# Image patch embedding, decayed attention, and routed plus shared experts

A Trainium2 kernel in raw Bass, and a series of changes to it. Each change is traced through the code, then its result is given.

The tensor engine convolves image patches in four groups, and a software-pipelined loop of `LAST` = 21 iterations carries 16 token tiles through normalisation, multi-head attention with decay, and top-2 routing. The vector and scalar engines evacuate eight named PSUM banks, Pool scatters routed rows into the DRAM buffer `buf`, and the sync engine loads inputs, weights and expert rows. A second loop of `NB` = 17 trips runs the experts, one trip holding overflow blocks, and writes results back to `buf`. Shared-expert pairs run partly inside the first loop, as listed in `SHARED`, and partly after the expert loop from `LATE` on. Every hand-over between engines goes by explicit semaphore counts, awaited before the consumer or the next writer.

## The inputs

The reference program's inputs, by name, type and shape:

~~~text
x: float32 [128, 64, 64, 3]
L0_tok_conv_w: float32 [16, 16, 15, 128]
L0_tok_conv_b: float32 [128]
L0_tok_gamma: float32 [128]
L0_tok_beta: float32 [128]
L0_tok_dense_w: float32 [128, 128]
L0_tok_dense_b: float32 [128]
L0_attn_wq: float32 [128, 128]
L0_attn_bq: float32 [128]
L0_attn_wk: float32 [128, 128]
L0_attn_bk: float32 [128]
L0_attn_wv: float32 [128, 128]
L0_attn_bv: float32 [128]
L0_attn_wg: float32 [128, 128]
L0_attn_bg: float32 [128]
L0_ffn_gate_w: float32 [64, 128]
L0_ffn_w1: float32 [64, 128, 64]
L0_ffn_w3: float32 [64, 128, 64]
L0_ffn_w2: float32 [64, 64, 128]
L0_ffn_sw1: float32 [128, 128]
L0_ffn_sw3: float32 [128, 128]
L0_ffn_sw2: float32 [128, 128]
~~~

## The kernel

This version passes the check below. Parts that the changes do not touch are left out, as marked.

~~~python
from contextlib import ExitStack
import numpy as np
import concourse.bass as bass
from concourse import mybir
F32 = mybir.dt.float32
BF16 = mybir.dt.bfloat16
I32 = mybir.dt.int32
U32 = mybir.dt.uint32
ALU = mybir.AluOpType
ACT = mybir.ActivationFunctionType
AX = mybir.AxisListType
P = 128
IMAGES, SIDE, CH = 128, 64, 3
PATCH = 16
GRID = SIDE // PATCH
T = GRID * GRID
TOKENS = IMAGES * T
NT = TOKENS // P
TG = 4
NG = NT // TG
GN = TG * P
TS = 2
NS = NT // TS
LATE = 6
GB = IMAGES // NG
KP = PATCH * PATCH * CH
NCH = KP // P
NL = 3
HC = NCH // NL
EDGE = PATCH * CH
HEADS = 8
HD = P // HEADS
QM = 4
NE = 64
TOPK = 2
CAP = 256
HID = 64
BLK = 128
EG = 4
NEG = NE // EG
NOV = 32
BIG = 1 << 20
LN_TOK, LN = 1e-3, 1e-5
ROUTE_SCALE = 2.5
ROWS = NE * CAP + NOV * BLK
assert (TOKENS * TOPK) // (BLK + 1) < NOV
def constants():
    ident = np.eye(P, dtype=np.float32)
    center = ident - np.float32(1.0 / P)
    gam = (1.0 - 2.0 ** (-5.0 - np.arange(HEADS, dtype=np.float32))).astype(np.float32)
    j, i = np.arange(P)[:, None], np.arange(P)[None, :]
    keep = (j // T == i // T) & (j >= i)
    decay = np.zeros((P, HEADS, P), np.float32)
    for h in range(HEADS):
        decay[:, h] = np.where(keep, gam[h] ** np.maximum(j - i, 0).astype(np.float32), 0.0)
# ... lines 56 to 62 left out
NC_CONST = 3 * P + 2 * NE + QM + HEADS * P
def tower(nc, xp, xe, wp, we, sq, w13, w2, vecs, rows, cst, out):
    ctx = ExitStack()
    with ctx:
        def sb(name, shape, dt=F32):
            return ctx.enter_context(nc.sbuf_tensor(name, shape, dt))
        def sem(name):
            return ctx.enter_context(nc.semaphore(name))
        buf = nc.dram_tensor("expert_rows", (ROWS, P), F32, kind="Internal").ap()
        C = sb("C", [P, NC_CONST])
# ... lines 73 to 79 left out
        V = sb("V", [P, 5])
        conv_b, gamma, beta, bq, bk = (V[:, n:n + 1] for n in range(5))
        R = sb("R", [P, 3 * P])
        vg_bias, dense_bias = R[:, 0:2 * P], R[:, 2 * P:3 * P]
        SQ = sb("SQ", [P, 8 * P + NE])
# ... lines 85 to 87 left out
        WP = sb("WP", [P, NL, 5, HC, P])
        W = sb("W", [P, NCH, P])
        WE = sb("WE", [2 * EDGE, 2, P])
        gdw = sb("gdw", [P, P])
        WD = sb("WD", [P, P])
# ... lines 93 to 98 left out
        FILLR = 16
        fill = sb("fill", [P, FILLR, P])
        XR = 8
        X = sb("X", [P, 2, NCH, GN])
        XE = sb("XE", [2 * EDGE, 2, 2, GN])
# ... lines 104 to 111 left out
        xnT = sb("xnT", [P, 2, P])
        qm = sb("qm", [P, 2, QM, P])
        kT = sb("kT", [P, 2, 2, P])
        vg = sb("vg", [P, 4, 2 * P])
        ST = sb("ST", [P, 2, HEADS, P])
# ... lines 117 to 124 left out
        OH = sb("OH", [P, 4, TOPK, NE], BF16)
# ... lines 126 to 133 left out
        NW = 6
        NY = 4
# ... lines 136 to 157 left out
        bank = [ctx.enter_context(nc.psum_tensor(f"bank{n}", [P, 512], F32)) for n in range(8)]
        CONV, A, TR, QK, VG, S0, S1, O = bank
        XT = A, S1
        GU = bank[2:4]
        Y = bank[4:6]
        SH1, SH3 = CONV[:, 0:TS * P], CONV[:, TS * P:2 * TS * P]
        c_in, decay_in, v_in, r_in, sq_in, we_in = (sem(n) for n in (
            "c_in", "decay_in", "v_in", "r_in", "sq_in", "we_in"))
        wp_in = [sem(f"wp_in{n}") for n in range(NL)]
        x_in = [[sem(f"x_in{n}_{part}") for part in range(NL + 1)] for n in range(2)]
        filled_tile, filled, pr_zeroed = sem("filled_tile"), sem("filled"), sem("pr_zeroed")
        spare_filled = sem("spare_filled")
# ... lines 170 to 175 left out
        xn_ready, xnT_ps, xnT_ready = sem("xn_ready"), sem("xnT_ps"), sem("xnT_ready")
        qk_ps, vg_ps, qk_ready, vg_ready, g_ready = (sem(n) for n in (
            "qk_ps", "vg_ps", "qk_ready", "vg_ready", "g_ready"))
        s_ps, st_ready, av_ps, av_read, h2stat, r3_ready, h2_ready = (sem(n) for n in (
            "s_ps", "st_ready", "av_ps", "av_read", "h2stat", "r3_ready", "h2_ready"))
        xf_ready, x2T_ps, x2T_ready, lg_ps, th_ready, oh_ready = (sem(n) for n in (
            "xf_ready", "x2T_ps", "x2T_ready", "lg_ps", "th_ready", "oh_ready"))
# ... lines 183 to 187 left out
        xb_in = [sem(f"xb_in{n}") for n in range(NW + 1)]
        ew_in = [sem(f"ew_in{n}") for n in range(NW + 1)]
        xbT_ps, xbT_ready, gu_ps, gs_ready, hT_ready, ey_ps, ys_ready = (sem(n) for n in (
            "xbT_ps", "xbT_ready", "gu_ps", "gs_ready", "hT_ready", "ey_ps", "ys_ready"))
        put, put_over = [sem(f"put{n}") for n in range(NY)], sem("put_over")
        sh_ps, shg_ready, shT_ready, so_ps, so_ready = (sem(n) for n in (
            "sh_ps", "shg_ready", "shT_ready", "so_ps", "so_ready"))
        pr_in = [sem(f"pr_in{n}") for n in range(NS)]
        fin_ready, stored = sem("fin_ready"), sem("stored")
        block = ctx.enter_context(nc.Block())
        NB = NEG + 1
        OVER = NEG - NY
        def group(i):
            return i if i < OVER else i - 1
        def loaded(i):
            return (NW, EG) if i == OVER else (group(i) % NW, group(i) // NW + 1)
        def run_before(g):
            return g + 1 if g < OVER else g + 2
        def stores(i):
            return sum(j != OVER for j in range(i % NY, min(i, NB), NY))
        MORE = NOV // EG - 1
        LAST = NT + 5
        SHARED = [TG * (NG - 1) - 1 + p for p in range(LATE)]
        assert all(i >= TS * p + TS + 3 for p, i in enumerate(SHARED)) and SHARED[-1] + 1 < LAST
        FILLS = NE * CAP // P // FILLR
        SPARES = NOV * BLK // P // FILLR
        assert FILLS * FILLR * P == NE * CAP and SPARES * FILLR * P == NOV * BLK
        def first_blocks(g):
            return buf[g * EG * CAP:(g + 1) * EG * CAP].rearrange("(e s) w -> s e w", e=EG)[0:BLK]
        @block.sync
        def _(sp):
            def load_group(g):
                if g >= 2:
                    sp.wait_ge(conv_ps, g - 1)
                for n in range(NL):
                    if g == 0:
                        sp.dma_start(WP[:, n], wp[n]).then_inc(wp_in[n], 16)
                    sp.dma_start(X[:, g % 2, n * HC:(n + 1) * HC], xp[g, :, n * HC:(n + 1) * HC]
                                 ).then_inc(x_in[g % 2][n], 16)
                sp.dma_start(XE[:, g % 2], xe[g]).then_inc(x_in[g % 2][NL], 16)
            load_group(0)
            sp.dma_start(WE[:, :, :], we.rearrange("(c k) d -> k c d", k=2 * EDGE)).then_inc(we_in, 16)
            sp.dma_start(V[:, :], vecs).then_inc(v_in, 16)
            sp.dma_start(SQ[:, :], sq).then_inc(sq_in, 16)
            sp.dma_start(C[:, 0:NC_CONST - HEADS * P], cst[:, 0:NC_CONST - HEADS * P]).then_inc(c_in, 16)
            sp.dma_start(R[:, :], rows.partition_broadcast(P)).then_inc(r_in, 16)
            load_group(1)
            sp.dma_start(decay, cst[:, NC_CONST - HEADS * P:]).then_inc(decay_in, 16)
            sp.wait_ge(filled_tile, 1)
            main = buf[0:NE * CAP].rearrange("(p r) w -> p r w", p=P)
            spare = buf[NE * CAP:].rearrange("(p r) w -> p r w", p=P)
            for n in range(FILLS):
                if n == 3:
                    load_group(2)
                sp.dma_start(main[:, n * FILLR:(n + 1) * FILLR], fill[:, :, :]).then_inc(filled, 16)
            load_group(3)
            for n in range(SPARES):
                sp.dma_start(spare[:, n * FILLR:(n + 1) * FILLR], fill[:, :, :]).then_inc(spare_filled, 16)
            def load_weights(g):
                if g >= NW:
                    sp.wait_ge(ey_ps, run_before(g - NW))
                sp.dma_start(w13s[:, g % NW], w13[g * EG:(g + 1) * EG].rearrange("e d n -> d e n")
                             ).then_inc(ew_in[g % NW], 16)
                sp.dma_start(w2s[HID:P, g % NW], w2[g * EG:(g + 1) * EG].rearrange("e d n -> d e n")
                             ).then_inc(ew_in[g % NW], 16)
            def load_rows(g):
                if g >= NW:
                    sp.wait_ge(xbT_ps, run_before(g - NW))
                sp.dma_start(xb[:, g % NW], first_blocks(g)).then_inc(xb_in[g % NW], 16)
            def load_overflow(n, e):
                row = sp.value_load(ovrow[0:1, bass.ds(n * EG + e, 1)], min_val=0,
                                    max_val=NE * CAP + (NOV - 1) * BLK)
                sp.dma_start(xb[:, NW, e], buf[bass.ds(row, BLK), :]).then_inc(xb_in[NW], 16)
                exp = sp.value_load(ovexp[0:1, bass.ds(n * EG + e, 1)], min_val=0, max_val=NE - 1)
                sp.dma_start(w13s[:, NW, e],
                             w13[bass.ds(exp, 1)].rearrange("e d n -> (e d) n")).then_inc(ew_in[NW], 16)
                sp.dma_start(w2s[HID:P, NW, e],
                             w2[bass.ds(exp, 1)].rearrange("e d n -> (e d) n")).then_inc(ew_in[NW], 16)
            def store_overflow(n, q):
                z = q % NY if q < NB else 0
                sp.wait_ge(ys_ready, q + 1)
                for e in range(EG):
                    row = sp.value_load(ovrow[0:1, bass.ds(n * EG + e, 1)], min_val=0,
                                        max_val=NE * CAP + (NOV - 1) * BLK)
                    sp.dma_start(buf[bass.ds(row, BLK), :], ys[:, z, e]).then_inc(put_over, 16)
            for q in range(NW):
                load_weights(q)
            for n in range(XR):
                sp.wait_ge(sent[n], 16 * TOPK * (NT // XR))
            for q in range(NW):
                load_rows(q)
            sp.wait_ge(list_ready, 1)
            sp.wait_ge(spare_filled, 16 * SPARES)
            for g in range(NW, NEG):
                if (g - NW) % 2 == 0 and (g - NW) // 2 < EG:
                    load_overflow(0, (g - NW) // 2)
                load_weights(g)
                load_rows(g)
            store_overflow(0, OVER)
            more = sp.value_load(ovn[0:1, 0:1], min_val=0, max_val=NOV // EG - 1)
            for n in range(MORE):
                with sp.If(more > n):
                    sp.wait_ge(ey_ps, NB + n)
                    for e in range(EG):
                        load_overflow(n + 1, e)
                    store_overflow(n + 1, NB + n)
            ov = out.rearrange("(t p) d -> p t d", p=P)
            for p in range(NS):
                sp.wait_ge(fin_ready, p + 1)
                sp.dma_start(ov[:, p * TS:(p + 1) * TS], h[:, p * TS:(p + 1) * TS]).then_inc(stored, 16)
            sp.wait_ge(stored, 16 * NS)
        @block.tensor
        def _(pe):
            def conv(g, j):
                if j % HC == 0:
                    pe.wait_ge(x_in[g % 2][j // HC], 16 * (g // 2 + 1))
                    if g == 0 and j < NCH:
                        pe.wait_ge(w_ready, j // HC + 1)
                    if g == 0 and j == NCH:
                        pe.wait_ge(we_in, 16)
                if j == 0 and g >= 1:
                    pe.wait_ge(yT_ready, g)
                if j < NCH:
                    w, x = W[:, j], X[:, g % 2, j]
                else:
                    w, x = WE[:, j - NCH], XE[:, g % 2, j - NCH]
                mm = nc.tensor.matmul(CONV[:, :], w, x, start=(j == 0), stop=(j == NCH + 1))
                if j == NCH + 1:
                    mm.then_inc(conv_ps, 1)
            def embed(t):
                pe.wait_ge(yT_ready, t // TG + 1)
                if t >= 1:
                    pe.wait_ge(h_ready, t)
                y = yT[:, t // TG % 2, t % TG * P:(t % TG + 1) * P]
                nc.tensor.transpose(A[:, 0:P], y, ident)
                nc.tensor.matmul(A[:, P:2 * P], y, WD[:, :], start=True, stop=True).then_inc(y_ps, 1)
            def turn_xn(t):
                pe.wait_ge(xn_ready, t + 1)
                if t >= 4:
                    pe.wait_ge(x2T_ready, t - 3)
                nc.tensor.transpose(TR[:, 0:P], xn[:, t % 2], ident).then_inc(xnT_ps, 1)
            def project(t):
                pe.wait_ge(xnT_ready, t + 1)
                if t >= 1:
                    pe.wait_ge(qk_ready, t)
                nc.tensor.matmul(QK[:, 0:P], wq, xnT[:, t % 2], start=True, stop=True)
                nc.tensor.matmul(QK[:, P:2 * P], wk, xnT[:, t % 2], start=True, stop=True).then_inc(qk_ps, 1)
                if t >= 1:
                    pe.wait_ge(vg_ready, t)
                nc.tensor.matmul(VG[:, 0:2 * P], xnT[:, t % 2], wvg, start=True, stop=True).then_inc(vg_ps, 1)
            def scores(t):
                pe.wait_ge(qk_ready, t + 1)
                if t >= 1:
                    pe.wait_ge(st_ready, 2 * t)
                for n, s in enumerate((S0, S1)):
                    mm = nc.tensor.matmul(s[:, :], kT[:, t % 2, n], qm[:, t % 2].rearrange("p a i -> p (a i)"),
                                          start=True, stop=True)
                mm.then_inc(s_ps, 1)
            def attend(t, n):
                if n == 0:
                    pe.wait_ge(vg_ready, t + 1)
                    if t >= 2:
                        pe.wait_ge(th_ready, t - 1)
                pe.wait_ge(st_ready, 2 * t + n + 1)
                for hh in range(n * QM, (n + 1) * QM):
                    mm = nc.tensor.matmul(O[:, hh * HD:(hh + 1) * HD], ST[:, t % 2, hh],
                                          vg[:, t % 4, hh * HD:(hh + 1) * HD], start=True, stop=True)
                if n == 1:
                    mm.then_inc(av_ps, 1)
            def places(t):
                pe.wait_ge(oh_ready, t + 1)
                if t == 0:
                    pe.wait_ge(before_ready, 1)
                    pe.wait_ge(ones_set, 1)
                if t >= 1:
                    pe.wait_ge(acc_ready, t)
                pe.wait_ge(av_read, min(t + 3, NT))
                pe.wait_ge(th_ready, t + 1)
                for k in range(TOPK):
                    mm = nc.tensor.matmul(O[:, 0:NE], before[:, :], OH[:, t % 4, k],
                                          start=(k == 0), stop=(t == 0 and k == TOPK - 1))
                if t >= 1:
                    mm = nc.tensor.matmul(O[:, 0:NE], ones[:, :], acc[:, t % 3], start=False, stop=True)
                mm.then_inc(pos_ps, 1)
            def turn_xf(t):
                pe.wait_ge(xf_ready, t + 1)
                pe.wait_ge(xnT_ready, min(t + 4, NT))
                nc.tensor.transpose(TR[:, 0:P], xrow[:, t % XR], ident).then_inc(x2T_ps, 1)
            def logits(t):
                pe.wait_ge(x2T_ready, t + 1)
                if t >= 1:
                    pe.wait_ge(pos_read, t)
                pe.wait_ge(av_read, min(t + 2, NT))
                nc.tensor.matmul(O[:, 0:NE], x2T[:, t], gw, start=True, stop=True).then_inc(lg_ps, 1)
            def shared_up(p):
                pe.wait_ge(x2T_ready, TS * (p + 1))
                if p == 0:
                    pe.wait_ge(yT_ready, NG)
                else:
                    pe.wait_ge(so_ready, p)
                x = x2T[:, p * TS:(p + 1) * TS].rearrange("p t n -> p (t n)")
                nc.tensor.matmul(SH1, s1, x, start=True, stop=True)
                nc.tensor.matmul(SH3, s3, x, start=True, stop=True).then_inc(sh_ps, 1)
            def shared_down(p):
                pe.wait_ge(shT_ready, p + 1)
                for n in range(TS):
                    mm = nc.tensor.matmul(SH1[:, n * P:(n + 1) * P], shT[:, n], s2, start=True, stop=True)
                mm.then_inc(so_ps, 1)
            for j in range(NCH + 2):
                conv(0, j)
            pe.wait_ge(c_in, 16)
            pe.wait_ge(sq_in, 16)
            pe.wait_ge(wd_in_ready, 1)
            nc.tensor.matmul(QK[:, 0:P], center, gdw[:, :], start=True, stop=True)
            nc.tensor.matmul(VG[:, 0:P], betab[:, :], dw, start=True, stop=True).then_inc(wd_ps, 1)
            pe.wait_ge(wd_ready, 1)
            pe.wait_ge(cvec_ready, 1)
            def conv_step(i, n):
                g, j = (i + 1) // TG + 1, 2 * ((i + 1) % TG) + n
                if i == 0:
                    conv(g, n)
                if g < NG:
                    conv(g, j)
            embed(0)
            for i in range(LAST):
                if 0 <= i - 2 < NT:
                    scores(i - 2)
                if 0 <= i - 4 < NT:
                    turn_xf(i - 4)
                if 0 <= i - 3 < NT:
                    attend(i - 3, 0)
                if i - 1 in SHARED:
                    shared_down(SHARED.index(i - 1))
                if 0 <= i - 1 < NT:
                    project(i - 1)
                if 0 <= i - 3 < NT:
                    attend(i - 3, 1)
                conv_step(i, 0)
                if i in SHARED:
                    shared_up(SHARED.index(i))
                if i < NT:
                    turn_xn(i)
                if 0 <= i - 5 < NT:
                    places(i - 5)
                if i + 1 < NT:
                    embed(i + 1)
                conv_step(i, 1)
                if 0 <= i - 4 < NT:
                    logits(i - 4)
            pe.wait_ge(acc_ready, NT)
            pe.wait_ge(pos_read, NT)
            nc.tensor.matmul(O[:, 0:NE], ones[:, :], acc[:, NT % 3], start=True, stop=True).then_inc(count_ps, 1)
            def turn_rows(q, u, v=0, first=False, back=2):
                if not first:
                    pe.wait_ge(xbT_ready, q - back + 1)
                for e in range(EG):
                    mm = nc.tensor.transpose(XT[u][:, e * BLK:(e + 1) * BLK], xb[:, v, e], ident)
                mm.then_inc(xbT_ps, 1)
            def gate_up(q, u, v=0, first=False, back=2):
                if not first:
                    pe.wait_ge(hT_ready, q - back + 1)
                pe.wait_ge(xbT_ready, q + 1)
                for e in range(EG):
                    mm = nc.tensor.matmul(GU[u][:, e * BLK:(e + 1) * BLK], w13s[:, v, e], xbT[:, u, e],
                                          start=True, stop=True)
                mm.then_inc(gu_ps, 1)
            def down(q, u, v=0, first=False, back=2):
                if not first:
                    pe.wait_ge(ys_ready, q - back + 1)
                pe.wait_ge(hT_ready, q + 1)
                for e in range(EG):
                    mm = nc.tensor.matmul(Y[u][:, e * P:(e + 1) * P], hT[HID:P, u, e], w2s[HID:P, v, e],
                                          start=True, stop=True)
                mm.then_inc(ey_ps, 1)
            for i in range(NB + 2):
                if i < NB:
                    v, uses = loaded(i)
                    pe.wait_ge(xb_in[v], 16 * uses)
                    turn_rows(i, i % 2, v, first=i < 2)
                if 0 <= i - 1 < NB:
                    q = i - 1
                    v, uses = loaded(q)
                    pe.wait_ge(ew_in[v], 32 * uses)
                    gate_up(q, q % 2, v, first=q < 2)
                if 0 <= i - 2 < NB:
                    down(i - 2, (i - 2) % 2, loaded(i - 2)[0], first=i - 2 < 2)
            for p in range(LATE, NS):
                shared_up(p)
                shared_down(p)
            more = pe.value_load(ovn[0:1, 0:1], min_val=0, max_val=NOV // EG - 1)
            for n in range(MORE):
                with pe.If(more > n):
                    pe.wait_ge(xb_in[NW], 16 * EG * (n + 2))
                    pe.wait_ge(ew_in[NW], 32 * EG * (n + 2))
                    turn_rows(n + NB, 0, NW, back=1)
                    gate_up(n + NB, 0, NW, back=1)
                    down(n + NB, 0, NW, back=1)
        @block.scalar
        def _(act):
            def evac_y(g):
                act.wait_ge(conv_ps, g + 1)
                if g == 0:
                    act.wait_ge(v_in, 16)
                if g >= 2:
                    act.wait_ge(y_ps, TG * (g - 1))
                nc.scalar.activation(yT[:, g % 2].rearrange("d (b p) -> d b p", p=T),
                                     CONV[:, :].rearrange("d (p b) -> d b p", p=T),
                                     ACT.Identity, bias=conv_b).then_inc(yT_ready, 1)
            def evac_xn(t):
                act.wait_ge(xnT_ps, t + 1)
                if t >= 2:
                    act.wait_ge(vg_ps, t - 1)
                nc.scalar.activation(xnT[:, t % 2], TR[:, 0:P], ACT.Copy).then_inc(xnT_ready, 1)
            def evac_qk(t):
# ... lines 502 to 505 left out
                if t >= 2:
                    act.wait_ge(s_ps, t - 1)
                for m in range(QM):
                    nc.scalar.activation(qm[:, t % 2, m], QK[:, 0:P], ACT.Identity,
                                         bias=bqm[:, m:m + 1], scale=head[:, m:m + 1])
                for n in range(2):
                    own = slice(n * P // 2, (n + 1) * P // 2)
                    ins = nc.scalar.activation(kT[own, t % 2, n], QK[own, P:2 * P], ACT.Identity, bias=bk[own])
                ins.then_inc(qk_ready, 1)
            def gates(t):
                act.wait_ge(vg_ready, t + 1)
                nc.scalar.activation(vg[:, t % 4, P:2 * P], vg[:, t % 4, P:2 * P], ACT.Silu).then_inc(g_ready, 1)
            def evac_xf(t):
                act.wait_ge(x2T_ps, t + 1)
                nc.scalar.activation(x2T[:, t], TR[:, 0:P], ACT.Copy).then_inc(x2T_ready, 1)
            def tanhs(t):
                act.wait_ge(lg_ps, t + 1)
                if t >= 2:
                    act.wait_ge(oh_ready, t - 1)
                nc.scalar.activation(th[:, t % 2], O[:, 0:NE], ACT.Tanh, scale=0.5).then_inc(th_ready, 1)
            def shared_gate(p):
                act.wait_ge(sh_ps, p + 1)
                if p >= 1:
                    act.wait_ge(shT_ready, p)
                nc.scalar.activation(shg[:, :], SH1, ACT.Silu).then_inc(shg_ready, 1)
# ... lines 531 to 547 left out
            def evac_rows(q, u, v=0, first=False, back=2):
                act.wait_ge(xbT_ps, q + 1)
                if not first:
                    act.wait_ge(gu_ps, q - back + 1)
                nc.scalar.activation(xbT[:, u].rearrange("p e s -> p (e s)"), XT[u][:, :], ACT.Copy
                                     ).then_inc(xbT_ready, 1)
            def gate(q, u, v=0, first=False, back=2):
                act.wait_ge(gu_ps, q + 1)
                if not first:
                    act.wait_ge(hT_ready, q - back + 1)
                nc.scalar.activation(gs[HID:P, u], GU[u][0:HID, :], ACT.Silu).then_inc(gs_ready, 1)
            for i in range(NB + 1):
                if i < NB:
                    evac_rows(i, i % 2, first=i < 2)
                if 0 <= i - 1 < NB:
                    gate(i - 1, (i - 1) % 2, first=i - 1 < 2)
            for p in range(LATE, NS):
                shared_gate(p)
            more = act.value_load(ovn[0:1, 0:1], min_val=0, max_val=NOV // EG - 1)
            for n in range(MORE):
                with act.If(more > n):
                    evac_rows(n + NB, 0, back=1)
                    gate(n + NB, 0, back=1)
        @block.vector
        def _(dve):
            steps = [0]
            def own(ins):
                steps[0] += 1
                ins.then_inc(dve_step, 1)
                dve.wait_ge(dve_step, steps[0])
            for n in range(NL):
                dve.wait_ge(wp_in[n], 16)
                c = slice(n * HC, (n + 1) * HC)
                own(nc.vector.tensor_tensor(W[:, c], WP[:, n, 0], WP[:, n, 1], ALU.add))
                for s in range(2, 5):
# ... lines 583 to 597 left out
            def step(ins):
                steps[0] += 1
                ins.then_inc(dve_step, 1)
                return steps[0]
# ... lines 602 to 646 left out
            def middle_steps(i):
                a, f = 0 <= i - 3 < NT, 0 <= i - 5 < NT
                t, u = i - 3, i - 5
                if a:
                    dve.wait_ge(av_ps, t + 1)
                    dve.wait_ge(g_ready, t + 1)
                    nc.vector.tensor_tensor(go[:, :], O[:, 0:P], vg[:, t % 4, P:2 * P], ALU.mult
                                            ).then_inc(av_read, 1)
                if a:
                    dve.wait_ge(av_read, t + 1)
                    nc.vector.tensor_tensor(h[:, t], h[:, t], go[:, :], ALU.add).then_inc(h2_ready, 1)
                if f:
                    dve.wait_ge(pos_ps, u + 1)
                    nc.vector.tensor_tensor(mpos[:, :, :], O[:, 0:NE].unsqueeze(1).broadcast_to([P, TOPK, NE]),
                                            OH[:, u % 4], ALU.mult).then_inc(pos_read, 1)
                if f:
                    dve.wait_ge(pos_read, u + 1)
                    f2 = step(nc.vector.tensor_reduce(pos[:, :], mpos[:, :, :], AX.X, ALU.add))
                if a:
                    dve.wait_ge(h2_ready, t + 1)
                    a3 = step(nc.vector.bn_stats(st3[:, t % 2], h[:, t]))
                if f:
                    dve.wait_ge(dve_step, f2)
                    step(nc.vector.tensor_scalar(over[:, :], pos[:, :], CAP - 0.5, float(BIG),
                                                 ALU.is_gt, ALU.mult))
                    f4 = step(nc.vector.scalar_tensor_tensor(out=place[:, :], in0=idx[:, u % 4],
                                                             scalar=float(CAP), in1=pos[:, :],
                                                             op0=ALU.mult, op1=ALU.add))
                if a:
                    dve.wait_ge(dve_step, a3)
                    nc.vector.bn_aggr(mv3[:, t % 2], st3[:, t % 2]).then_inc(h2stat, 1)
                if f:
                    dve.wait_ge(dve_step, f4)
                    nc.vector.tensor_tensor(slots[:, :, u], over[:, :], place[:, :], ALU.add).then_inc(slot_ready, 1)
            def bias_vg(t):
                dve.wait_ge(vg_ps, t + 1)
                if t >= 4:
                    dve.wait_ge(av_ps, t - 3)
                nc.vector.tensor_tensor(vg[:, t % 4], VG[:, 0:2 * P], vg_bias, ALU.add).then_inc(vg_ready, 1)
            def norm_h(t):
                dve.wait_ge(r2_ready, t + 1)
                if t >= 2:
                    dve.wait_ge(xnT_ps, t - 1)
                nc.vector.tensor_scalar(xn[:, t % 2], h[:, t], mv2[:, t % 2, 0:1], rs2[:, t % 2],
                                        ALU.subtract, ALU.mult).then_inc(xn_ready, 1)
            def norm_h2(t):
                dve.wait_ge(r3_ready, t + 1)
                if t >= XR:
                    dve.wait_ge(sent[t % XR], 16 * TOPK * (t // XR))
                    dve.wait_ge(x2T_ps, t - XR + 1)
                nc.vector.tensor_scalar(xrow[:, t % XR], h[:, t], mv3[:, t % 2, 0:1], rs3[:, t % 2],
                                        ALU.subtract, ALU.mult).then_inc(xf_ready, 1)
            def decay_scores(t):
                dve.wait_ge(s_ps, t + 1)
                if t == 0:
                    dve.wait_ge(decay_in, 16)
                if t >= 2:
                    dve.wait_ge(av_ps, t - 1)
                for n, s in enumerate((S0, S1)):
                    nc.vector.tensor_tensor(
                        ST[:, t % 2, n * QM:(n + 1) * QM].rearrange("p a i -> p (a i)"), s[:, :],
                        decay[:, n * 512:(n + 1) * 512], ALU.mult).then_inc(st_ready, 1)
            def shared_hidden(p):
                dve.wait_ge(shg_ready, p + 1)
                if p >= 1:
                    dve.wait_ge(so_ps, p)
                nc.vector.tensor_tensor(shT[:, :].rearrange("p t n -> p (t n)"), SH3, shg[:, :],
                                        ALU.mult).then_inc(shT_ready, 1)
            def shared_add(p):
                dve.wait_ge(so_ps, p + 1)
                hp = h[:, p * TS:(p + 1) * TS].rearrange("p t n -> p (t n)")
                nc.vector.tensor_tensor(hp, SH1, hp, ALU.add).then_inc(so_ready, 1)
            for i in range(LAST):
                head_steps(i)
                if 0 <= i - 2 < NT:
                    decay_scores(i - 2)
                if i - 1 in SHARED:
                    shared_add(SHARED.index(i - 1))
                if i < NT:
                    norm_h(i)
                if 0 <= i - 1 < NT:
                    bias_vg(i - 1)
                middle_steps(i)
                if i in SHARED:
                    shared_hidden(SHARED.index(i))
                if 0 <= i - 3 < NT:
                    norm_h2(i - 3)
            dve.wait_ge(count_ps, 1)
            own(nc.vector.scalar_tensor_tensor(out=ovv[:, :], in0=O[:, 0:NE], scalar=BLK + 0.5, in1=left,
                                               op0=ALU.is_gt, op1=ALU.mult))
            for n in range(NOV // 8):
                src, dst = (ovv, ovw) if n % 2 == 0 else (ovw, ovv)
                own(nc.vector.max(ovl[:, 8 * n:8 * n + 8], src[:, :]))
                if n < NOV // 8 - 1:
                    own(nc.vector.match_replace(dst[:, :], ovl[:, 8 * n:8 * n + 8], src[:, :], 0.0))
            own(nc.vector.tensor_scalar(ovf[:, :], ovl[:, :], -1.0, float(NE), ALU.mult, ALU.add))
            nc.vector.tensor_scalar(ovm[:, :], ovl[:, :], 0.5, None, ALU.is_gt)
            own(nc.vector.tensor_scalar(ova[:, :], expert[:, 0:NOV], -1.0, -float(BLK), ALU.add, ALU.mult))
            own(nc.vector.tensor_tensor(ovm[:, :], ovm[:, :], ova[:, :], ALU.mult))
            own(nc.vector.scalar_tensor_tensor(out=ovm[:, :], in0=expert[:, 0:NOV], scalar=float(BLK),
                                               in1=ovm[:, :], op0=ALU.mult, op1=ALU.add))
            nc.vector.scalar_tensor_tensor(out=ovrow[:, :], in0=ovf[:, :], scalar=float(CAP),
                                           in1=ovm[:, :], op0=ALU.mult, op1=ALU.add)
            nc.vector.tensor_scalar(ovexp[:, :], ovf[:, :], float(NE - 1), None, ALU.min)
            own(nc.vector.tensor_scalar(ovc[:, :], ovl[:, ::EG], 0.5, None, ALU.is_gt))
            own(nc.vector.tensor_reduce(ovs[:, :], ovc[:, 1:], AX.X, ALU.add))
            nc.vector.tensor_copy(ovn[:, :], ovs[:, :]).then_inc(list_ready, 1)
            def hidden(q, u, v=0, first=False, back=2):
                dve.wait_ge(gs_ready, q + 1)
                if not first:
                    dve.wait_ge(ey_ps, q - back + 1)
                nc.vector.tensor_tensor(hT[HID:P, u].rearrange("p e s -> p (e s)"), GU[u][HID:P, :],
                                        gs[HID:P, u], ALU.mult).then_inc(hT_ready, 1)
            def evac_out(q, u):
                dve.wait_ge(ey_ps, q + 1)
                z = q % NY if q < NB else 0
                if q >= NY:
                    dve.wait_ge(put[z], 16 * (stores(q) if q < NB else stores(NY * NB)))
                if q >= NB or q == OVER + NY:
                    dve.wait_ge(put_over, 16 * EG * max(q - NB + 1, 1))
                nc.vector.tensor_copy(ys[:, z].rearrange("p e n -> p (e n)"), Y[u][:, :]).then_inc(ys_ready, 1)
            for i in range(NB + 2):
                if 0 <= i - 1 < NB:
                    hidden(i - 1, (i - 1) % 2, first=i - 1 < 2)
                if 0 <= i - 2 < NB:
                    evac_out(i - 2, (i - 2) % 2)
            for p in range(LATE, NS):
                shared_hidden(p)
                shared_add(p)
            more = dve.value_load(ovn[0:1, 0:1], min_val=0, max_val=NOV // EG - 1)
            for n in range(MORE):
                with dve.If(more > n):
                    hidden(n + NB, 0, back=1)
                    evac_out(n + NB, 0)
            for p in range(NS):
                dve.wait_ge(pr_in[p], 16 * TOPK * TS)
# ... lines 783 to 793 left out
        def _(pool):
            steps = [0]
            def own(ins):
                steps[0] += 1
                ins.then_inc(pool_step, 1)
                pool.wait_ge(pool_step, steps[0])
            pool.memset(kT[:, :, :, :], 0.0).then_inc(kT_zeroed, 1)
            pool.memset(fill[:, :, :], 0.0).then_inc(filled_tile, 1)
            pool.memset(mhalf[:, :], -0.5)
# ... lines 803 to 805 left out
            def rstd(t, stat, eps, mv, ve, rs, ready):
                pool.wait_ge(stat, t + 1)
                own(pool.tensor_scalar(ve[:, t % 2], mv[:, t % 2, 1:2], 1.0, eps, ALU.mult, ALU.add))
                pool.tensor_tensor(rs[:, t % 2], ve[:, t % 2], mhalf[:, :], ALU.pow).then_inc(ready, 1)
            def accumulate(t):
                pool.wait_ge(oh_ready, t + 1)
                if t >= 2:
                    pool.wait_ge(pos_ps, t - 1)
                own(pool.tensor_tensor(acc[:, (t + 1) % 3], acc[:, t % 3], OH[:, t % 4, 0], ALU.add))
                pool.tensor_tensor(acc[:, (t + 1) % 3], acc[:, (t + 1) % 3], OH[:, t % 4, 1], ALU.add
                                   ).then_inc(acc_ready, 1)
                pool.wait_ge(acc_ready, t + 1)
            def send(t, k):
                pool.wait_ge(slot_ready, t + 1)
                pool.wait_ge(xf_ready, t + 1)
                if t == 0:
                    pool.wait_ge(filled, 16 * FILLS)
                pool.indirect_dma_start(
                    buf, bass.IndirectOffsetOnAxis(ap=slots[:, k, t:t + 1], axis=0),
                    xrow[:, t % XR], None, bounds_check=NE * CAP - 1, oob_is_err=False
                ).then_inc(sent[t % XR], 16)
# ... lines 827 to 842 left out
            pool.memset(pr[:, :, :, :], 0.0).then_inc(pr_zeroed, 1)
            for q in range(NB):
                if q != OVER:
                    pool.wait_ge(ys_ready, q + 1)
                    pool.dma_start(first_blocks(group(q)), ys[:, q % NY]).then_inc(put[q % NY], 16)
# ... lines 848 to 852 left out
            for z in range(NY):
                pool.wait_ge(put[z], 16 * stores(NY * NB + z))
            pool.wait_ge(pr_zeroed, 1)
            for t in range(NT):
# ... lines 857 to 861 left out
def kernel(x, L0_tok_conv_w, L0_tok_conv_b, L0_tok_gamma, L0_tok_beta, L0_tok_dense_w, L0_tok_dense_b,
# ... lines 863 to 867 left out
    img = x.reshape(NG, GB, GRID, PATCH, GRID, PATCH, CH).transpose(0, 3, 5, 6, 2, 4, 1)
    xp = np.ascontiguousarray(img).reshape(NG, NCH, P, GN).transpose(0, 2, 1, 3)
    xe = np.zeros((NG, 4, EDGE, GRID, GRID, GB), x.dtype)
    xe[:, 0, :, 1:] = img[:, PATCH - 1].reshape(NG, EDGE, GRID, GRID, GB)[:, :, :-1]
    xe[:, 1, :, :-1] = img[:, 0].reshape(NG, EDGE, GRID, GRID, GB)[:, :, 1:]
    xe[:, 2, :, :, 1:] = img[:, :, PATCH - 1].reshape(NG, EDGE, GRID, GRID, GB)[:, :, :, :-1]
    xe[:, 3, :, :, :-1] = img[:, :, 0].reshape(NG, EDGE, GRID, GRID, GB)[:, :, :, 1:]
    xe = xe.reshape(NG, 2, 2 * EDGE, GN).transpose(0, 2, 1, 3)
    cw = np.asarray(L0_tok_conv_w).reshape(PATCH, PATCH, 5, CH, P)
    wp = np.zeros((5, PATCH, PATCH, CH, P), cw.dtype)
# ... lines 878 to 881 left out
    wp[4, 1:] = cw[:-1, :, 4]
    wp = wp.reshape(5, NL, HC, P, P).transpose(1, 3, 0, 2, 4)
    we = np.concatenate([cw[0, :, 3].reshape(EDGE, P), cw[PATCH - 1, :, 4].reshape(EDGE, P),
                         cw[:, 0, 1].reshape(EDGE, P), cw[:, PATCH - 1, 2].reshape(EDGE, P)])
# ... lines 886 to 894 left out
    for name, a in (("xp", xp), ("xe", xe), ("wp", wp), ("we", we), ("sq", sq), ("w13", w13),
# ... lines 896 to 898 left out
        args.append(nc.dram_tensor(name, a.shape, mybir.dt.from_np(a.dtype), kind="ExternalInput").ap())
    res = nc.dram_tensor("out", (TOKENS, P), F32, kind="ExternalOutput").ap()
# ... lines 901 to 904 left out
~~~

## The check

Each version is built for the chip and then run in the instruction-level simulator with its race detector on. The run must end, and the outputs must be finite and agree with the reference within bounds. A version can fail by a data race (a PSUM bank conflict among them), a semaphore race, a deadlock, NaN or inf, wrong values, a read of memory that it has not written, or a refusal by the build. The simulator fills memory that was never written with NaN and refuses most reads of bytes that still belong to an earlier tile.

## Change 1, to the kernel above

~~~diff
--- before.py
+++ after.py
@@ -219,12 +219,12 @@
             def load_group(g):
                 if g >= 2:
                     sp.wait_ge(conv_ps, g - 1)
-                for n in range(NL):
+                for n in range(2):
                     if g == 0:
                         sp.dma_start(WP[:, n], wp[n]).then_inc(wp_in[n], 16)
                     sp.dma_start(X[:, g % 2, n * HC:(n + 1) * HC], xp[g, :, n * HC:(n + 1) * HC]
                                  ).then_inc(x_in[g % 2][n], 16)
-                sp.dma_start(XE[:, g % 2], xe[g]).then_inc(x_in[g % 2][NL], 16)
+                sp.dma_start(XE[:, g % 2], xe[g]).then_inc(x_in[g % 2][2], 16)
             load_group(0)
             sp.dma_start(WE[:, :, :], we.rearrange("(c k) d -> k c d", k=2 * EDGE)).then_inc(we_in, 16)
             sp.dma_start(V[:, :], vecs).then_inc(v_in, 16)
~~~

The change makes `load_group` loop over two chunks in place of `NL` and signals the `XE` load on `x_in[g % 2][2]`. Two things are to be checked: whether each `x_in` semaphore that `conv` awaits is posted by the load of the data it then reads, and whether all `NL` slices of `WP` are loaded and signalled on `wp_in` for the loop that builds `W`.

`conv` enters a new chunk at j = 0, 2, 4 and 6 and awaits `x_in[0][0]` to `x_in[0][3]`. `HC` is still 2, so the two trips of `load_group` fill chunks 0 to 3 of `X` and signal indices 0 and 1. Index 2 now receives its 16 from the `XE` load, and index 3 receives nothing. The wait at j = 4 therefore passes although chunks 4 and 5 were never loaded, and the wait at j = 6 could never pass.

Neither fault is met first, because a second wait stands at j = 4: `pe.wait_ge(w_ready, j // HC + 1)` needs 3. `WP[:, 2]` is loaded by the same loop, which ends at n = 1, so `wp_in[2]` stays 0. The vector engine runs `for n in range(NL)` and parks on its third trip at `dve.wait_ge(wp_in[n], 16)`, before it builds `W[:, 4:6]`.

The tensor engine then holds at j = 4 without reading the unloaded chunks. `conv_ps` stays 0, and the sync engine parks in `load_group(2)`, which needs 1. No engine can move the others on.

Verdict: it deadlocks.

Result: the version deadlocked.

~~~text
DeadlockException: Deadlock detected!
simulate(): machine quiescent with 29 timeline(s) still parked — deadlock:
  core 0 I-1748: parked on DeviceAcquire { device: Engine { engine: PE, component: WAIT_STAGE }, role: OTHER, parts: DeviceParts { mask: 65535, mode: 0 } }
  core 0 I-1748: parked on SemWait { wait: SyncWait { sync_type: semaphore, id: 123, ant_name: Some("w_ready"), wait_mode: sem_ge_imm, wait_value: Some(3), wait_reg: None }, receive_overhead_ns: 29 }
  core 0 I-1749: parked on DeviceAcquire { device: Engine { engine: PE, component: WAIT_STAGE }, role: OTHER, parts: DeviceParts { mask: 65535, mode: 0 } }
  core 0 I-1751: parked on DeviceAcquire { device: Engine { engine: PE, component: WAIT_STAGE }, role: OTHER, parts: DeviceParts { mask: 65535, mode: 0 } }
[cut]
~~~

## Change 2, to the kernel above

~~~diff
--- before.py
+++ after.py
@@ -21,7 +21,7 @@
 GN = TG * P
 TS = 2
 NS = NT // TS
-LATE = 6
+LATE = 3
 GB = IMAGES // NG
 KP = PATCH * PATCH * CH
 NCH = KP // P
@@ -727,10 +727,10 @@
                 if 0 <= i - 1 < NT:
                     bias_vg(i - 1)
                 middle_steps(i)
+                if 0 <= i - 3 < NT:
+                    norm_h2(i - 3)
                 if i in SHARED:
                     shared_hidden(SHARED.index(i))
-                if 0 <= i - 3 < NT:
-                    norm_h2(i - 3)
             dve.wait_ge(count_ps, 1)
             own(nc.vector.scalar_tensor_tensor(out=ovv[:, :], in0=O[:, 0:NE], scalar=BLK + 0.5, in1=left,
                                                op0=ALU.is_gt, op1=ALU.mult))
~~~

The change lowers `LATE` from 6 to 3, so more shared-expert pairs run after the main loop, and moves `norm_h2` ahead of `shared_hidden`. Two things are to be checked: whether the tensor, scalar and vector engines still run the same pairs in an order that satisfies `sh_ps`, `shT_ready` and `so_ready`, and whether `norm_h2` can finish its waits without anything that `shared_hidden` releases.

`SHARED` becomes [11, 12, 13], so the tensor and vector loops handle pairs 0 to 2. The tails `for p in range(LATE, NS)` on the tensor, scalar and vector engines handle pairs 3 to 7, which makes eight. `shared_up(3)` awaits `so_ready` ≥ 3, reached by `shared_add(2)` in vector iteration 14. From there each pair runs `sh_ps`, `shg_ready`, `shT_ready`, `so_ps`, `so_ready` in turn, each to p + 1, and `shared_up(p + 1)` awaits the last. The pairs use bank `CONV`, while the expert loop uses `A`, `S1`, `TR`, `QK`, `VG` and `S0`, so moving three pairs behind it shares no bank.

`norm_h2(i - 3)` awaits `r3_ready` = i - 2, which `rstd` raises after the `h2stat` that `middle_steps(i)` has just issued. For t ≥ 8 it also awaits 32 on `sent[t % XR]`, from the two sends of tile t - 8, whose slots came from vector iteration i - 6. `x2T_ps` ≥ t - 7 comes from tensor iteration i - 7. `shared_hidden` raises only `shT_ready`, awaited by `shared_down` in tensor iteration i + 1 and by the next `shared_gate`. None of the three counts depends on it.

Verdict: it passes the check.

Result: the version passed the check.

## Change 3, on top of change 2

~~~diff
--- before.py
+++ after.py
@@ -283,14 +283,12 @@
                     load_overflow(0, (g - NW) // 2)
                 load_weights(g)
                 load_rows(g)
-            store_overflow(0, OVER)
             more = sp.value_load(ovn[0:1, 0:1], min_val=0, max_val=NOV // EG - 1)
             for n in range(MORE):
                 with sp.If(more > n):
                     sp.wait_ge(ey_ps, NB + n)
                     for e in range(EG):
                         load_overflow(n + 1, e)
-                    store_overflow(n + 1, NB + n)
             ov = out.rearrange("(t p) d -> p t d", p=P)
             for p in range(NS):
                 sp.wait_ge(fin_ready, p + 1)
~~~

The change removes both calls of `store_overflow` from the sync engine's program, leaving the overflow loads in place. Two things are to be checked: whether `put_over` still reaches each count that `evac_out` awaits before it rewrites a slot of `ys`, and whether the overflow rows of `buf` hold their expert outputs before the final rows are gathered from it.

`evac_out` rewrites `ys[:, z]` with z = q % 4. `OVER` is 12 and `NY` is 4, so q = 16 reuses slot 0, which held the overflow trip's outputs. Its condition `q == OVER + NY` is true, and it awaits `put_over` ≥ 16 * 4 * max(16 - 17 + 1, 1) = 64. The increments for that are the four stores of `store_overflow(0, OVER)`, 16 each. With both calls gone the body never runs and `put_over` stays 0.

The vector engine parks in `evac_out(16)` with `ys_ready` at 16. Pool needs 17 for its store of q = 16. The vector tail is never entered, so `shared_hidden(3)` does not raise `shT_ready` to 4 and the tensor engine parks in `shared_down(3)`. The scalar engine then lacks `sh_ps` = 5 in `shared_gate(4)`, and the sync engine waits for `fin_ready` = 1, which lies behind the vector engine.

The overflow rows are a second fault: Pool's store skips `OVER`, so those rows of `buf` would not receive the outputs of trip 12. The vector engine parks before any final row is produced, so the deadlock is met first.

Verdict: it deadlocks.

Result: the version deadlocked.

~~~text
DeadlockException: Deadlock detected!
simulate(): machine quiescent with 14 timeline(s) still parked — deadlock:
  The program has branches, so an instruction said to be still to come may never run.
  Core 0: DVE is stuck at I-4162 (TensorCopy, kernel.py:765): put_over (Sem200) is 0 and must be >= 64. Nothing found on this core adds to it.
  Core 0: PE is stuck at I-2372 (Matmult, kernel.py:392): shT_ready (Sem203) is 3 and must be >= 4. DVE I-4165 (TensorTensor, kernel.py:711) would add 1, but comes 2 instructions after I-4162, where DVE is stuck; 4 more instructions would add to it.
  Core 0: SP is stuck at I-1269 (DMACopy, kernel.py:295): fin_ready (Sem214) is 0 and must be >= 1. DVE I-4280 (TensorScalarPtr, kernel.py:784) would add 1, but comes 65 instructions after I-4162, where DVE is stuck; 7 more instructions would add to it.
[cut]
~~~
